# A change to a kernel

A Trainium2 kernel in Tile for eight cores. Each change is traced through the code before it is run; then its result is given, and at the end why.

## The inputs

From the reference program:

~~~python
kernel_name = 'mk_decoder_postln_d1_seqx_r4_54f300'
~~~

The reference program's inputs, by name, type and shape, before any split over the cores:

~~~text
x: bfloat16 [1, 2048, 256]
ctx_1024: bfloat16 [1, 1601, 256]
L0_attn_wq: bfloat16 [256, 256]
L0_attn_bq: bfloat16 [256]
L0_attn_wk: bfloat16 [256, 256]
L0_attn_bk: bfloat16 [256]
L0_attn_wv: bfloat16 [256, 256]
L0_attn_bv: bfloat16 [256]
L0_attn_wo: bfloat16 [256, 256]
L0_attn_bo: bfloat16 [256]
L0_xattn_learnable_matrix: bfloat16 [256, 256]
L0_ffn_shared_w1: bfloat16 [1024, 256]
L0_ffn_shared_w2: bfloat16 [256, 1024]
L0_ffn_experts_w1: bfloat16 [8, 1024, 256]
L0_ffn_experts_w2: bfloat16 [8, 256, 1024]
L0_ffn_gate_w: bfloat16 [8, 256]
~~~

## The kernel

This version passes the check below.

~~~python
import numpy as np
from concourse import mybir, bass
import ml_dtypes
BF = mybir.dt.bfloat16
F32 = mybir.dt.float32
AF = mybir.ActivationFunctionType
OP = mybir.AluOpType
PSUM = bass.MemoryType.PSUM
NKB = 16
UNITS = [[k] for k in range(8)] + [[8, 9], [10, 11, 12], [13, 14, 15]]
def input_shard_spec():
    return {}
def _mask_table():
    k = np.arange(128)[None, :, None]
    i = np.arange(16)[None, None, :]
    r = np.arange(8)[:, None, None]
    m = (k <= 8 * i + r).astype(np.float32)
    m = np.tile(m[:, :, None, :], (1, 1, 4, 1)).reshape(8, 128, 64)
    return m.astype(ml_dtypes.bfloat16)
def kernel(tc, ins, outs):
    nc = tc.nc
    V, A, PE, G, SP = nc.vector, nc.scalar, nc.tensor, nc.gpsimd, nc.sync
    x = ins["x"]
    ctx = ins["ctx_1024"]
    masks_d = nc.inline_tensor(_mask_table(), name="masks_d")
    ident_d = nc.inline_tensor(np.eye(128).astype(ml_dtypes.bfloat16), name="ident_d")
    par = (np.arange(128) % 32) // 16
    pm_d = nc.inline_tensor(
        np.stack([(par == 0) * 0.25, (par == 1) * 0.25], 1).astype(np.float32), name="pm_d"
    )
    pid = SP.partition_id()
    from contextlib import ExitStack
    es = ExitStack()
    with es:
        cp = es.enter_context(tc.tile_pool(name="const", bufs=1))
        wp = es.enter_context(tc.tile_pool(name="wts", bufs=1))
        sb = es.enter_context(tc.tile_pool(name="sb", bufs=1))
        TT = sb.tile([128, 2, 1664], BF, name="TT")
        Tn = sb.tile([128, 13, 256], BF, name="Tn")
        Lm = cp.tile([128, 2, 256], BF, name="Lm")
        ident = cp.tile([128, 128], BF, name="ident")
        A.dma_start(out=Lm[:], in_=ins["L0_xattn_learnable_matrix"].rearrange("(c p) d -> p c d", p=128))
        for c in range(2):
            w = 800
            SP.dma_start_transpose(out=TT[:, :, c * w:(c + 1) * w], in_=ctx[0, c * w:(c + 1) * w, :])
        for c in range(2):
            A.dma_start(out=TT[:, c, 1600:1601], in_=ctx[0, 1600:1601, c * 128:(c + 1) * 128].rearrange("a p -> p a"))
        xT = sb.tile([128, 2, 2048], BF, name="xT")
        xl = sb.tile([128, 2, 256], BF, name="xl")
        xlT = sb.tile([128, 2, 256], BF, name="xlT")
        xv = x[0].rearrange("(t p e) d -> e p t d", p=128, e=8)
        SP.dma_start(out=xl[:], in_=xv[bass.ds(pid, 1)].rearrange("e p t d -> p (e t) d"))
        for c in range(4):
            SP.dma_start_transpose(out=xT[:, :, c * 512:(c + 1) * 512], in_=x[0, c * 512:(c + 1) * 512, :])
        A.dma_start(out=ident[:], in_=ident_d[:, :])
        wq = cp.tile([128, 2, 256], BF, name="wq")
        wk = cp.tile([128, 2, 256], BF, name="wk")
        wv = cp.tile([128, 2, 256], BF, name="wv")
        for t, n in ((wq, "wq"), (wk, "wk"), (wv, "wv")):
            A.dma_start(out=t[:], in_=ins["L0_attn_" + n].rearrange("(c p) d -> p c d", p=128))
        bq = cp.tile([128, 2], BF, name="bq")
        bk = cp.tile([128, 2], BF, name="bk")
        pm = cp.tile([128, 2], F32, name="pm")
        bqf = cp.tile([128, 2], F32, name="bqf")
        bkf = cp.tile([128, 2], F32, name="bkf")
        G.dma_start(out=bq[:], in_=ins["L0_attn_bq"].rearrange("(c p) -> p c", p=128))
        G.dma_start(out=bk[:], in_=ins["L0_attn_bk"].rearrange("(c p) -> p c", p=128))
        G.dma_start(out=pm[:], in_=pm_d[:, :])
        bvb = cp.tile([128, 256], BF, name="bvb")
        G.dma_start(out=bvb[:], in_=ins["L0_attn_bv"][:].partition_broadcast(128))
        bo = cp.tile([1, 256], BF, name="bo")
        G.dma_start(out=bo[:], in_=ins["L0_attn_bo"].rearrange("(a d) -> a d", a=1))
        mask = cp.tile([128, 64], BF, name="mask")
        SP.dma_start(out=mask[:], in_=masks_d[bass.ds(pid, 1)].rearrange("e p f -> p (e f)"))
        A.dma_start(out=Tn[:, 0:12, :], in_=ctx[0, 0:1536, :].rearrange("(k p) d -> p k d", p=128))
        A.dma_start(out=Tn[0:65, 12, :], in_=ctx[0, 1536:1601, :])
        ones1 = cp.tile([1, 128], BF, name="ones1")
        G.memset(ones1[:], 1.0)
        Vaug = sb.tile([128, 16, 16, 32], BF, name="Vaug")
        G.memset(Vaug[:, :, :, 16:32], 1.0)
        WoP = cp.tile([128, 4, 256], BF, name="WoP")
        G.memset(WoP[:], 0.0)
        wo_v = ins["L0_attn_wo"].rearrange("(t c d) n -> c d t n", c=4, d=16)
        for c in range(4):
            A.dma_start(out=WoP[32 * c:32 * c + 16, :, :], in_=wo_v[c])
        gwT = cp.tile([128, 2, 8], BF, name="gwT")
        for c in range(2):
            G.dma_start(out=gwT[:, c, :], in_=ins["L0_ffn_gate_w"][:, c * 128:(c + 1) * 128].rearrange("e p -> p e"))
        Id2 = cp.tile([128, 2, 256], BF, name="Id2")
        G.memset(Id2[:], 0.0)
        for c in range(2):
            G.tensor_copy(Id2[:, c, c * 128:(c + 1) * 128], ident[:])
        W1T = wp.tile([128, 2, 9, 1024], BF, name="W1T")
        W2T = wp.tile([128, 8, 9, 256], BF, name="W2T")
        for e in range(9):
            s1 = ins["L0_ffn_shared_w1"][:, :] if e == 0 else ins["L0_ffn_experts_w1"][e - 1]
            s2 = ins["L0_ffn_shared_w2"][:, :] if e == 0 else ins["L0_ffn_experts_w2"][e - 1]
            SP.dma_start_transpose(out=W1T[:, :, e, :], in_=s1)
            SP.dma_start_transpose(out=W2T[:, :, e, :], in_=s2)
        V.tensor_copy(bqf[:], bq[:])
        V.tensor_copy(bkf[:], bk[:])
        tact = sb.tile([128, 13, 256], BF, name="tact")
        Mb = cp.tile([128, 2, 256], BF, name="Mb")
        KT = sb.tile([128, 2, 2048], BF, name="KT")
        Qp = sb.tile([128, 2, 2, 256], BF, name="Qp")
        oT = sb.tile([128, 4, 256], BF, name="oT")
        onr = sb.tile([128, 2, 16, 32], BF, name="onr")
        G.memset(onr[:], 0.0)
        with tc.tile_pool(name="pts", bufs=4) as pts, \
                tc.tile_pool(name="psS", bufs=2, space=PSUM) as psS, \
                tc.tile_pool(name="psO", bufs=1, space=PSUM) as psO, \
                tc.tile_pool(name="psM", bufs=2, space=PSUM) as psM:
            for kp in range(7):
                n = 2 if kp < 6 else 1
                m = 128 if kp < 6 else 65
                t = psM.tile([128, 512], F32, name="pm")
                for j in range(n):
                    kt = 2 * kp + j
                    for c in range(2):
                        PE.matmul(t[0:m, j * 256:(j + 1) * 256], TT[:, c, kt * 128:kt * 128 + m], Lm[:, c, :], start=(c == 0), stop=(c == 1))
                A.activation(tact[0:m, 2 * kp:2 * kp + n, :], t[0:m, 0:n * 256], AF.Gelu)
            pq = psM.tile([128, 512], BF, name="pm")
            for t in range(2):
                for c in range(2):
                    PE.transpose(pq[:, c * 256 + t * 128:c * 256 + t * 128 + 128], xl[:, t, c * 128:(c + 1) * 128], ident[:])
            V.tensor_copy(xlT[:], pq[:])
            for h in range(2):
                q = psM.tile([128, 512], F32, name="pm")
                for c in range(2):
                    PE.matmul(q[:, 0:256], wq[:, c, h * 128:(h + 1) * 128], xlT[:, c, :], start=(c == 0), stop=(c == 1))
                for e in range(2):
                    V.tensor_scalar(Qp[:, h, e, :], q[:, 0:256], bqf[:, h:h + 1], pm[:, e:e + 1], OP.add, OP.mult)
            def kproj(h, ch):
                t = psM.tile([128, 512], F32, name="pm")
                for c in range(2):
                    PE.matmul(t[:], wk[:, c, h * 128:(h + 1) * 128], xT[:, c, ch * 512:(ch + 1) * 512], start=(c == 0), stop=(c == 1))
                V.tensor_scalar(KT[:, h, ch * 512:(ch + 1) * 512], t[:], bkf[:, h:h + 1], None, OP.add)
            def vproj(kb0):
                t = psM.tile([128, 512], F32, name="pm")
                for j in range(2):
                    kb = kb0 + j
                    for c in range(2):
                        PE.matmul(t[:, j * 256:(j + 1) * 256], xT[:, c, kb * 128:(kb + 1) * 128], wv[:, c, :], start=(c == 0), stop=(c == 1))
                for j in range(2):
                    V.tensor_tensor(Vaug[:, kb0 + j, :, 0:16], t[:, j * 256:(j + 1) * 256].rearrange("p (h d) -> p h d", h=16), bvb[:].rearrange("p (h d) -> p h d", h=16), OP.add)
            for h in range(2):
                po = psO.tile([128, 2, 512], F32, name="po")
                pend = []
                def pv(item):
                    pt, kbs, p = item
                    off = 0
                    for kb in kbs:
                        nq = 256 - 16 * kb
                        for c in range(4):
                            b, e = c // 2, c % 2
                            PE.matmul(po[32 * c:32 * c + 32, p, 16 * kb:256], Vaug[:, kb, 8 * h + 4 * p + c, :],
                                      pt[:, b, off + e * nq:off + (e + 1) * nq], start=(kb == 0), stop=(kb == 15), tile_position=(0, 32 * c))
                        off += 2 * nq
                for u, kbs in enumerate(UNITS):
                    if u in (0, 4, 8, 9):
                        kproj(h, (0, 4, 8, 9).index(u))
                    if h == 0:
                        for kb in kbs:
                            if kb % 2 == 0:
                                vproj(kb)
                    if h == 0 and u == 9:
                        vproj(12)
                    for p in range(2):
                        st = psS.tile([128, 2, 512], F32, name="st")
                        pt = pts.tile([128, 2, 512], BF, name="pt")
                        off = 0
                        for kb in kbs:
                            nq = 256 - 16 * kb
                            for b in range(2):
                                s = 2 * p + b
                                PE.matmul(st[:, b, off:off + 2 * nq], KT[32 * s:32 * s + 32, h, kb * 128:(kb + 1) * 128],
                                          Qp[32 * s:32 * s + 32, h, :, 16 * kb:256], start=True, stop=True, tile_position=(32 * s, 0))
                            off += 2 * nq
                        A.activation(pt[:, :, 0:off], st[:, :, 0:off], AF.Exp)
                        o2 = 0
                        for kb in kbs:
                            nq = 256 - 16 * kb
                            for b in range(2):
                                v = pt[:, b, o2:o2 + 2 * nq].rearrange("p (e q) -> p e q", e=2)[:, :, 0:16]
                                V.tensor_tensor(v, v, mask[:, 0:32].rearrange("p (e q) -> p e q", e=2), OP.mult)
                            o2 += 2 * nq
                        pend.append((pt, kbs, p))
                        if len(pend) > 1:
                            pv(pend.pop(0))
                while pend:
                    pv(pend.pop(0))
                tr = sb.tile([128, 16, 32], F32, name="tr")
                rl = sb.tile([128, 16], F32, name="rl")
                for p in range(2):
                    V.transpose(tr[:, 8 * p:8 * p + 8, :], po[:, p, 0:256])
                V.reciprocal(rl[:], tr[:, :, 16])
                V.tensor_tensor(onr[:, h, :, 0:16], tr[:, :, 0:16], rl[:].unsqueeze(2).to_broadcast([128, 16, 16]), OP.mult)
                V.transpose(oT[:, 2 * h:2 * h + 2, :], onr[:, h, :, :])
            for c in range(2):
                t = psM.tile([128, 512], F32, name="pm")
                for kt in range(13):
                    m = 128 if kt < 12 else 65
                    PE.matmul(t[:, 0:256], tact[0:m, kt, c * 128:(c + 1) * 128], Tn[0:m, kt, :], start=(kt == 0), stop=(kt == 12))
                V.tensor_copy(Mb[:, c, :], t[:, 0:256])
        nhalf = cp.tile([128, 1], F32, name="nhalf")
        G.memset(nhalf[:], -0.5)
        x1 = sb.tile([128, 2, 256], BF, name="x1")
        x1T = sb.tile([128, 2, 256], BF, name="x1T")
        x2 = sb.tile([128, 2, 256], BF, name="x2")
        x2T = sb.tile([128, 2, 256], BF, name="x2T")
        gts = sb.tile([128, 2, 8], F32, name="gts")
        acc = sb.tile([128, 2, 256], F32, name="acc")
        mine = sb.tile([128, 2, 256], BF, name="mine")
        every = sb.tile([128, 2, 8, 256], BF, name="every")
        with tc.tile_pool(name="st", bufs=2) as sp, \
                tc.tile_pool(name="psA", bufs=2, space=PSUM) as psA:
            def ln(dst, src):
                s6 = sp.tile([128, 6], F32, name="s6")
                mv = sp.tile([128, 2], F32, name="mv")
                rs = sp.tile([128, 1], F32, name="rs")
                V.bn_stats(s6[:], src)
                V.bn_aggr(mv[:], s6[:])
                V.tensor_scalar(rs[:], mv[:, 1:2], 1e-5, None, OP.add)
                G.tensor_tensor(rs[:], rs[:], nhalf[:], OP.pow)
                V.tensor_scalar(dst, src, mv[:, 0:1], rs[:], OP.subtract, OP.mult)
            def trp(dst, src, t):
                ps = psA.tile([128, 2, 128], BF, name="tp")
                for c in range(2):
                    PE.transpose(ps[:, c, :], src[:, t, c * 128:(c + 1) * 128], ident[:])
                V.tensor_copy(dst[:, :, t * 128:(t + 1) * 128], ps[:])
            for t in range(2):
                sl = slice(t * 128, (t + 1) * 128)
                pa = psA.tile([128, 256], F32, name="pa")
                for j in range(4):
                    PE.matmul(pa[:], oT[:, j, sl], WoP[:, j, :], start=(j == 0), stop=False)
                for c in range(2):
                    PE.matmul(pa[:], xlT[:, c, sl], Id2[:, c, :], start=False, stop=False)
                PE.matmul(pa[:], ones1[:], bo[:], start=False, stop=True)
                ln(x1[:, t, :], pa[:])
                trp(x1T, x1, t)
                pb = psA.tile([128, 256], F32, name="pa")
                for c in range(2):
                    PE.matmul(pb[:], x1T[:, c, sl], Mb[:, c, :], start=(c == 0), stop=False)
                for c in range(2):
                    PE.matmul(pb[:], x1T[:, c, sl], Id2[:, c, :], start=False, stop=(c == 1))
                ln(x2[:, t, :], pb[:])
                trp(x2T, x2, t)
                pg = psA.tile([128, 256], F32, name="pa")
                for c in range(2):
                    PE.matmul(pg[:, 0:8], x2T[:, c, sl], gwT[:, c, :], start=(c == 0), stop=(c == 1))
                lg = sp.tile([128, 8], F32, name="lg")
                m8 = sp.tile([128, 8], F32, name="m8")
                dx = sp.tile([128, 8], F32, name="dx")
                ex = sp.tile([128, 8], F32, name="ex")
                sm = sp.tile([128, 1], F32, name="sm")
                V.tensor_copy(lg[:], pg[:, 0:8])
                V.max(m8[:], lg[:])
                V.tensor_scalar(dx[:], lg[:], m8[:, 0:1], None, OP.subtract)
                A.activation(ex[:], dx[:], AF.Exp)
                V.scalar_tensor_tensor(ex[:], lg[:], m8[:, 1:2], ex[:], OP.is_ge, OP.mult)
                V.reduce_sum(sm[:], ex[:], axis=mybir.AxisListType.X)
                V.reciprocal(sm[:], sm[:])
                V.tensor_scalar(gts[:, t, :], ex[:], sm[:], None, OP.mult)
        with tc.tile_pool(name="hp", bufs=2) as hp, \
                tc.tile_pool(name="st2", bufs=2) as sp, \
                tc.tile_pool(name="psH", bufs=2, space=PSUM) as psH, \
                tc.tile_pool(name="psY", bufs=2, space=PSUM) as psY:
            for e in range(9):
                hT = hp.tile([128, 8, 256], BF, name="hT")
                for g in range(2):
                    ph = psH.tile([128, 4, 256], F32, name="ph")
                    for i in range(4):
                        hc = 4 * g + i
                        for c in range(2):
                            PE.matmul(ph[:, i, :], W1T[:, c, e, hc * 128:(hc + 1) * 128], x2T[:, c, :], start=(c == 0), stop=(c == 1))
                    A.activation(hT[:, 4 * g:4 * g + 4, :], ph[:], AF.Silu)
                for t in range(2):
                    py = psY.tile([128, 256], F32, name="py")
                    for hc in range(8):
                        PE.matmul(py[:], hT[:, hc, t * 128:(t + 1) * 128], W2T[:, hc, e, :], start=(hc == 0), stop=(hc == 7))
                    if e == 0:
                        V.tensor_tensor(acc[:, t, :], py[:], x2[:, t, :], OP.add)
                    else:
                        V.scalar_tensor_tensor(acc[:, t, :], py[:], gts[:, t, e - 1:e], acc[:, t, :], OP.mult, OP.add)
            for t in range(2):
                s6 = sp.tile([128, 6], F32, name="s6")
                mv = sp.tile([128, 2], F32, name="mv")
                rs = sp.tile([128, 1], F32, name="rs")
                V.bn_stats(s6[:], acc[:, t, :])
                V.bn_aggr(mv[:], s6[:])
                V.tensor_scalar(rs[:], mv[:, 1:2], 1e-5, None, OP.add)
                G.tensor_tensor(rs[:], rs[:], nhalf[:], OP.pow)
                V.tensor_scalar(mine[:, t, :], acc[:, t, :], mv[:, 0:1], rs[:], OP.subtract, OP.mult)
            with tc.collective(replica_groups=[list(range(8))], shared_outs=[every[:]], sems=1) as cc:
                (recv,) = cc.sems
                inc = cc.remote_dma_broadcast_einops(every[:], mine[:], remote_sem=recv, repeat="R p t d -> S p t R d")
                cc.wait_inc(recv, inc, acquire=[every[:]])
            SP.dma_start(out=outs[0][0].rearrange("(t p r) d -> p t r d", t=2, p=128), in_=every[:])
~~~

## The check

Each version is built for the chip and then run in the instruction-level simulator with its race detector on. The run must end, and the outputs must be finite and agree with the reference within bounds. A version can fail by a data race, a semaphore race, a deadlock, NaN or inf, wrong values, a read of memory that it has not written, or a refusal by the build. The simulator fills memory that was never written with NaN and refuses most reads of bytes that still belong to an earlier tile. Tile gives a tile its slot at its first write; tiles of one tag take their slots in the order in which the code first writes them, while other ready work may be reordered; a deadlock over slots is found when the kernel is built.

## Change 1, to the kernel above

~~~diff
--- before.py
+++ after.py
@@ -1,3 +1,4 @@
+from contextlib import ExitStack
 import numpy as np
 from concourse import mybir, bass
 import ml_dtypes
@@ -17,124 +18,119 @@
     m = (k <= 8 * i + r).astype(np.float32)
     m = np.tile(m[:, :, None, :], (1, 1, 4, 1)).reshape(8, 128, 64)
     return m.astype(ml_dtypes.bfloat16)
+def _const_table():
+    par = (np.arange(128) % 32) // 16
+    pm = np.stack([(par == 0) * 0.25, (par == 1) * 0.25], 1)
+    cb = np.eye(256) - 1.0 / 256.0
+    cb = cb.reshape(2, 128, 256).transpose(1, 0, 2).reshape(128, 512)
+    m = np.concatenate([np.eye(128), cb, pm, np.full((128, 128), 1.0 / 256.0)], 1)
+    return m.astype(ml_dtypes.bfloat16)
 def kernel(tc, ins, outs):
     nc = tc.nc
     V, A, PE, G, SP = nc.vector, nc.scalar, nc.tensor, nc.gpsimd, nc.sync
+    ET = mybir.EngineType
     x = ins["x"]
     ctx = ins["ctx_1024"]
     masks_d = nc.inline_tensor(_mask_table(), name="masks_d")
-    ident_d = nc.inline_tensor(np.eye(128).astype(ml_dtypes.bfloat16), name="ident_d")
-    par = (np.arange(128) % 32) // 16
-    pm_d = nc.inline_tensor(
-        np.stack([(par == 0) * 0.25, (par == 1) * 0.25], 1).astype(np.float32), name="pm_d"
-    )
-    pid = SP.partition_id()
-    from contextlib import ExitStack
-    es = ExitStack()
-    with es:
+    const_d = nc.inline_tensor(_const_table(), name="const_d")
+    with ExitStack() as es:
         cp = es.enter_context(tc.tile_pool(name="const", bufs=1))
         wp = es.enter_context(tc.tile_pool(name="wts", bufs=1))
         sb = es.enter_context(tc.tile_pool(name="sb", bufs=1))
+        xT = sb.tile([128, 2, 2048], BF, name="xT")
+        xlT = sb.tile([128, 2, 256], BF, name="xlT")
         TT = sb.tile([128, 2, 1664], BF, name="TT")
         Tn = sb.tile([128, 13, 256], BF, name="Tn")
-        Lm = cp.tile([128, 2, 256], BF, name="Lm")
-        ident = cp.tile([128, 128], BF, name="ident")
-        A.dma_start(out=Lm[:], in_=ins["L0_xattn_learnable_matrix"].rearrange("(c p) d -> p c d", p=128))
-        for c in range(2):
-            w = 800
-            SP.dma_start_transpose(out=TT[:, :, c * w:(c + 1) * w], in_=ctx[0, c * w:(c + 1) * w, :])
-        for c in range(2):
-            A.dma_start(out=TT[:, c, 1600:1601], in_=ctx[0, 1600:1601, c * 128:(c + 1) * 128].rearrange("a p -> p a"))
-        xT = sb.tile([128, 2, 2048], BF, name="xT")
-        xl = sb.tile([128, 2, 256], BF, name="xl")
-        xlT = sb.tile([128, 2, 256], BF, name="xlT")
-        xv = x[0].rearrange("(t p e) d -> e p t d", p=128, e=8)
-        SP.dma_start(out=xl[:], in_=xv[bass.ds(pid, 1)].rearrange("e p t d -> p (e t) d"))
-        for c in range(4):
-            SP.dma_start_transpose(out=xT[:, :, c * 512:(c + 1) * 512], in_=x[0, c * 512:(c + 1) * 512, :])
-        A.dma_start(out=ident[:], in_=ident_d[:, :])
+        W1T = wp.tile([128, 2, 9, 1024], BF, name="W1T")
+        W2T = wp.tile([128, 8, 9, 256], BF, name="W2T")
+        mask = cp.tile([128, 64], BF, name="mask")
+        cst = cp.tile([128, 770], BF, name="cst")
+        ident = cst[:, 0:128]
+        Cb = cst[:, 128:640].rearrange("p (c d) -> p c d", c=2)
+        pm = cst[:, 640:642]
+        avg = cst[:, 642:770]
         wq = cp.tile([128, 2, 256], BF, name="wq")
         wk = cp.tile([128, 2, 256], BF, name="wk")
         wv = cp.tile([128, 2, 256], BF, name="wv")
-        for t, n in ((wq, "wq"), (wk, "wk"), (wv, "wv")):
-            A.dma_start(out=t[:], in_=ins["L0_attn_" + n].rearrange("(c p) d -> p c d", p=128))
+        Lm = cp.tile([128, 2, 256], BF, name="Lm")
         bq = cp.tile([128, 2], BF, name="bq")
         bk = cp.tile([128, 2], BF, name="bk")
-        pm = cp.tile([128, 2], F32, name="pm")
-        bqf = cp.tile([128, 2], F32, name="bqf")
-        bkf = cp.tile([128, 2], F32, name="bkf")
+        bo2 = cp.tile([128, 2], BF, name="bo2")
+        bvb = cp.tile([128, 256], BF, name="bvb")
+        bo = cp.tile([1, 256], BF, name="bo")
+        gwT = cp.tile([128, 2, 8], BF, name="gwT")
+        WoP = cp.tile([128, 4, 256], BF, name="WoP")
+        ones1 = cp.tile([1, 128], BF, name="ones1")
+        nhalf = cp.tile([128, 2], F32, name="nhalf")
+        Vaug = sb.tile([128, 16, 16, 32], BF, name="Vaug")
+        onr = sb.tile([128, 2, 16, 32], BF, name="onr")
+        A.preload_act_table_set("exp_and_others")
+        SP.dma_start_transpose(out=xT[:, :, 0:512], in_=x[0, 0:512, :])
+        pid = SP.partition_id()
+        xv = x[0].rearrange("(t e) d -> e t d", e=8)
+        SP.dma_start_transpose(out=xlT[:], in_=xv[bass.ds(pid, 1)].rearrange("e t d -> (e t) d"))
+        for c in range(1, 4):
+            SP.dma_start_transpose(out=xT[:, :, c * 512:(c + 1) * 512], in_=x[0, c * 512:(c + 1) * 512, :])
+        SP.dma_start(out=mask[:], in_=masks_d[bass.ds(pid, 1)].rearrange("e p f -> p (e f)"))
+        for t, n in ((wk, "wk"), (wq, "wq"), (wv, "wv")):
+            A.dma_start(out=t[:], in_=ins["L0_attn_" + n].rearrange("(c p) d -> p c d", p=128))
+        G.dma_start(out=bk[:], in_=ins["L0_attn_bk"].rearrange("(c p) -> p c", p=128))
         G.dma_start(out=bq[:], in_=ins["L0_attn_bq"].rearrange("(c p) -> p c", p=128))
-        G.dma_start(out=bk[:], in_=ins["L0_attn_bk"].rearrange("(c p) -> p c", p=128))
-        G.dma_start(out=pm[:], in_=pm_d[:, :])
-        bvb = cp.tile([128, 256], BF, name="bvb")
+        G.dma_start(out=cst[:], in_=const_d[:, :])
         G.dma_start(out=bvb[:], in_=ins["L0_attn_bv"][:].partition_broadcast(128))
-        bo = cp.tile([1, 256], BF, name="bo")
-        G.dma_start(out=bo[:], in_=ins["L0_attn_bo"].rearrange("(a d) -> a d", a=1))
-        mask = cp.tile([128, 64], BF, name="mask")
-        SP.dma_start(out=mask[:], in_=masks_d[bass.ds(pid, 1)].rearrange("e p f -> p (e f)"))
-        A.dma_start(out=Tn[:, 0:12, :], in_=ctx[0, 0:1536, :].rearrange("(k p) d -> p k d", p=128))
-        A.dma_start(out=Tn[0:65, 12, :], in_=ctx[0, 1536:1601, :])
-        ones1 = cp.tile([1, 128], BF, name="ones1")
+        V1 = Vaug[:].rearrange("p k h d -> p (k h) d").bitcast(F32)
+        onebits = float(np.array([0x3F803F80], np.uint32).view(np.float32)[0])
+        for j in range(4):
+            V.memset(V1[:, j * 64:(j + 1) * 64, 8:16], onebits)
+        G.memset(WoP[:], 0.0)
+        G.memset(onr[:], 0.0)
         G.memset(ones1[:], 1.0)
-        Vaug = sb.tile([128, 16, 16, 32], BF, name="Vaug")
-        G.memset(Vaug[:, :, :, 16:32], 1.0)
-        WoP = cp.tile([128, 4, 256], BF, name="WoP")
-        G.memset(WoP[:], 0.0)
+        G.memset(nhalf[:], -0.5)
+        G.memset(TT[:, :, 1600:1664], 0.0)
+        G.memset(Tn[64:128, 12, :], 0.0)
+        G.dma_start(out=Lm[:], in_=ins["L0_xattn_learnable_matrix"].rearrange("(c p) d -> p c d", p=128))
+        for c in range(2):
+            SP.dma_start_transpose(out=TT[:, :, c * 800:(c + 1) * 800], in_=ctx[0, c * 800:(c + 1) * 800, :])
+        for c in range(2):
+            G.dma_start(out=TT[:, c, 1600:1601], in_=ctx[0, 1600:1601, c * 128:(c + 1) * 128].rearrange("a p -> p a"))
+        G.dma_start(out=Tn[:, 0:12, :], in_=ctx[0, 0:1536, :].rearrange("(k p) d -> p k d", p=128))
+        G.dma_start(out=Tn[0:65, 12, :], in_=ctx[0, 1536:1601, :])
         wo_v = ins["L0_attn_wo"].rearrange("(t c d) n -> c d t n", c=4, d=16)
         for c in range(4):
-            A.dma_start(out=WoP[32 * c:32 * c + 16, :, :], in_=wo_v[c])
-        gwT = cp.tile([128, 2, 8], BF, name="gwT")
+            G.dma_start(out=WoP[32 * c:32 * c + 16, :, :], in_=wo_v[c])
+        G.dma_start(out=bo2[:], in_=ins["L0_attn_bo"].rearrange("(c p) -> p c", p=128))
+        G.dma_start(out=bo[:], in_=ins["L0_attn_bo"].rearrange("(a d) -> a d", a=1))
         for c in range(2):
             G.dma_start(out=gwT[:, c, :], in_=ins["L0_ffn_gate_w"][:, c * 128:(c + 1) * 128].rearrange("e p -> p e"))
-        Id2 = cp.tile([128, 2, 256], BF, name="Id2")
-        G.memset(Id2[:], 0.0)
-        for c in range(2):
-            G.tensor_copy(Id2[:, c, c * 128:(c + 1) * 128], ident[:])
-        W1T = wp.tile([128, 2, 9, 1024], BF, name="W1T")
-        W2T = wp.tile([128, 8, 9, 256], BF, name="W2T")
         for e in range(9):
             s1 = ins["L0_ffn_shared_w1"][:, :] if e == 0 else ins["L0_ffn_experts_w1"][e - 1]
             s2 = ins["L0_ffn_shared_w2"][:, :] if e == 0 else ins["L0_ffn_experts_w2"][e - 1]
             SP.dma_start_transpose(out=W1T[:, :, e, :], in_=s1)
             SP.dma_start_transpose(out=W2T[:, :, e, :], in_=s2)
-        V.tensor_copy(bqf[:], bq[:])
-        V.tensor_copy(bkf[:], bk[:])
+        tp = sb.tile([128, 13, 256], F32, name="tp")
         tact = sb.tile([128, 13, 256], BF, name="tact")
+        Mf = cp.tile([128, 2, 256], F32, name="Mf")
+        Mh = cp.tile([128, 2, 256], BF, name="Mh")
         Mb = cp.tile([128, 2, 256], BF, name="Mb")
         KT = sb.tile([128, 2, 2048], BF, name="KT")
         Qp = sb.tile([128, 2, 2, 256], BF, name="Qp")
         oT = sb.tile([128, 4, 256], BF, name="oT")
-        onr = sb.tile([128, 2, 16, 32], BF, name="onr")
-        G.memset(onr[:], 0.0)
-        with tc.tile_pool(name="pts", bufs=4) as pts, \
-                tc.tile_pool(name="psS", bufs=2, space=PSUM) as psS, \
+        with tc.tile_pool(name="pts", bufs=6) as pts, \
+                tc.tile_pool(name="psS", bufs=3, space=PSUM) as psS, \
                 tc.tile_pool(name="psO", bufs=1, space=PSUM) as psO, \
-                tc.tile_pool(name="psM", bufs=2, space=PSUM) as psM:
-            for kp in range(7):
-                n = 2 if kp < 6 else 1
-                m = 128 if kp < 6 else 65
-                t = psM.tile([128, 512], F32, name="pm")
-                for j in range(n):
-                    kt = 2 * kp + j
-                    for c in range(2):
-                        PE.matmul(t[0:m, j * 256:(j + 1) * 256], TT[:, c, kt * 128:kt * 128 + m], Lm[:, c, :], start=(c == 0), stop=(c == 1))
-                A.activation(tact[0:m, 2 * kp:2 * kp + n, :], t[0:m, 0:n * 256], AF.Gelu)
-            pq = psM.tile([128, 512], BF, name="pm")
-            for t in range(2):
-                for c in range(2):
-                    PE.transpose(pq[:, c * 256 + t * 128:c * 256 + t * 128 + 128], xl[:, t, c * 128:(c + 1) * 128], ident[:])
-            V.tensor_copy(xlT[:], pq[:])
-            for h in range(2):
-                q = psM.tile([128, 512], F32, name="pm")
-                for c in range(2):
-                    PE.matmul(q[:, 0:256], wq[:, c, h * 128:(h + 1) * 128], xlT[:, c, :], start=(c == 0), stop=(c == 1))
+                tc.tile_pool(name="psM", bufs=1, space=PSUM) as psM, \
+                tc.manual_schedule(engines={ET.PE, ET.Activation}):
+            def qproj(h):
+                q = psS.tile([128, 2, 512], F32, name="st")
+                for c in range(2):
+                    PE.matmul(q[:, 0, 0:256], wq[:, c, h * 128:(h + 1) * 128], xlT[:, c, :], start=(c == 0), stop=(c == 1))
                 for e in range(2):
-                    V.tensor_scalar(Qp[:, h, e, :], q[:, 0:256], bqf[:, h:h + 1], pm[:, e:e + 1], OP.add, OP.mult)
+                    V.tensor_scalar(Qp[:, h, e, :], q[:, 0, 0:256], bq[:, h:h + 1], pm[:, e:e + 1], OP.add, OP.mult)
             def kproj(h, ch):
                 t = psM.tile([128, 512], F32, name="pm")
                 for c in range(2):
                     PE.matmul(t[:], wk[:, c, h * 128:(h + 1) * 128], xT[:, c, ch * 512:(ch + 1) * 512], start=(c == 0), stop=(c == 1))
-                V.tensor_scalar(KT[:, h, ch * 512:(ch + 1) * 512], t[:], bkf[:, h:h + 1], None, OP.add)
+                V.tensor_scalar(KT[:, h, ch * 512:(ch + 1) * 512], t[:], bk[:, h:h + 1], None, OP.add)
             def vproj(kb0):
                 t = psM.tile([128, 512], F32, name="pm")
                 for j in range(2):
@@ -142,131 +138,186 @@
                     for c in range(2):
                         PE.matmul(t[:, j * 256:(j + 1) * 256], xT[:, c, kb * 128:(kb + 1) * 128], wv[:, c, :], start=(c == 0), stop=(c == 1))
                 for j in range(2):
-                    V.tensor_tensor(Vaug[:, kb0 + j, :, 0:16], t[:, j * 256:(j + 1) * 256].rearrange("p (h d) -> p h d", h=16), bvb[:].rearrange("p (h d) -> p h d", h=16), OP.add)
-            for h in range(2):
-                po = psO.tile([128, 2, 512], F32, name="po")
-                pend = []
-                def pv(item):
-                    pt, kbs, p = item
+                    V.tensor_tensor(Vaug[:, kb0 + j, :, 0:16], t[:, j * 256:(j + 1) * 256].rearrange("p (h d) -> p h d", h=16),
+                                    bvb[:].rearrange("p (h d) -> p h d", h=16), OP.add)
+            def tproj(kp):
+                n = min(2, 13 - 2 * kp)
+                t = psM.tile([128, 512], F32, name="pm")
+                for j in range(n):
+                    kt = 2 * kp + j
+                    for c in range(2):
+                        PE.matmul(t[:, j * 256:(j + 1) * 256], TT[:, c, kt * 128:(kt + 1) * 128], Lm[:, c, :], start=(c == 0), stop=(c == 1))
+                V.tensor_copy(tp[:, 2 * kp:2 * kp + n, :], t[:, 0:n * 256])
+            def gelu():
+                A.activation(tact[:, 0:7, :], tp[:, 0:7, :], AF.Gelu)
+                A.activation(tact[:, 7:13, :], tp[:, 7:13, :], AF.Gelu)
+                A.preload_act_table_set("exp_and_others")
+            def mproj(c):
+                t = psM.tile([128, 512], F32, name="pm")
+                for kt in range(13):
+                    PE.matmul(t[:, 0:256], tact[:, kt, c * 128:(c + 1) * 128], Tn[:, kt, :], start=(kt == 0), stop=(kt == 12))
+                V.tensor_copy(Mf[:, c, :], t[:, 0:256])
+                V.tensor_copy(Mh[:, c, :], Mf[:, c, :])
+            def mcenter():
+                t = psM.tile([128, 512], F32, name="pm")
+                for c in range(2):
+                    PE.matmul(t[:, 0:256], avg, Mh[:, c, :], start=(c == 0), stop=(c == 1))
+                for c in range(2):
+                    V.tensor_tensor(Mb[:, c, :], Mf[:, c, :], t[:, 0:256], OP.subtract)
+            steps = [(h, kbs) for h in range(2) for kbs in UNITS]
+            NS = len(steps)
+            fill = {i: [] for i in range(NS + 2)}
+            def add(i, f, *a):
+                fill[i].append((f, a))
+            add(0, vproj, 0); add(1, vproj, 2); add(2, kproj, 0, 1); add(3, vproj, 4)
+            add(4, vproj, 6); add(4, tproj, 0); add(5, kproj, 0, 2); add(5, tproj, 1)
+            add(6, vproj, 8); add(6, kproj, 0, 3); add(7, vproj, 10); add(7, tproj, 2); add(8, vproj, 12)
+            add(8, vproj, 14); add(9, kproj, 1, 0); add(9, tproj, 3); add(10, tproj, 4)
+            add(11, tproj, 5); add(12, tproj, 6); add(13, kproj, 1, 1)
+            add(15, kproj, 1, 2); add(17, kproj, 1, 3)
+            add(16, mproj, 0); add(18, mproj, 1); add(19, mcenter)
+            sts, pend, po = {}, {}, {}
+            def S(i):
+                h, kbs = steps[i]
+                sts[i] = [psS.tile([128, 2, 512], F32, name="st") for _ in range(2)]
+                off = 0
+                for kb in kbs:
+                    nq = 256 - 16 * kb
+                    for s in range(4):
+                        PE.matmul(sts[i][s // 2][:, s % 2, off:off + 2 * nq], KT[32 * s:32 * s + 32, h, kb * 128:(kb + 1) * 128],
+                                  Qp[32 * s:32 * s + 32, h, :, 16 * kb:256], start=True, stop=True, tile_position=(32 * s, 0))
+                    off += 2 * nq
+            def EX(i):
+                h, kbs = steps[i]
+                w = sum(2 * (256 - 16 * kb) for kb in kbs)
+                pend[i] = []
+                for p in range(2):
+                    pt = pts.tile([128, 2, 512], BF, name="pt")
+                    A.activation(pt[:, :, 0:w], sts[i][p][:, :, 0:w], AF.Exp)
+                    o2 = 0
+                    for kb in kbs:
+                        nq = 256 - 16 * kb
+                        v = pt[:, :, o2:o2 + 2 * nq].rearrange("p b (e q) -> p b e q", e=2)[:, :, :, 0:16]
+                        V.tensor_tensor(v, v, mask[:].rearrange("p (b e q) -> p b e q", b=2, e=2), OP.mult)
+                        o2 += 2 * nq
+                    pend[i].append(pt)
+            def PV(i):
+                h, kbs = steps[i]
+                if h not in po:
+                    po[h] = psO.tile([128, 512], F32, name="po")
+                for p in range(2):
+                    pt = pend[i][p]
                     off = 0
                     for kb in kbs:
                         nq = 256 - 16 * kb
                         for c in range(4):
                             b, e = c // 2, c % 2
-                            PE.matmul(po[32 * c:32 * c + 32, p, 16 * kb:256], Vaug[:, kb, 8 * h + 4 * p + c, :],
-                                      pt[:, b, off + e * nq:off + (e + 1) * nq], start=(kb == 0), stop=(kb == 15), tile_position=(0, 32 * c))
+                            PE.matmul(po[h][32 * c:32 * c + 32, p * 256 + 16 * kb:(p + 1) * 256], Vaug[:, kb, 8 * h + 4 * p + c, :],
+                                      pt[:, b, off + e * nq:off + (e + 1) * nq], start=(kb == 0 and p == 0), stop=(kb == 15 and p == 1),
+                                      tile_position=(0, 32 * c), skip_group_check=True)
                         off += 2 * nq
-                for u, kbs in enumerate(UNITS):
-                    if u in (0, 4, 8, 9):
-                        kproj(h, (0, 4, 8, 9).index(u))
-                    if h == 0:
-                        for kb in kbs:
-                            if kb % 2 == 0:
-                                vproj(kb)
-                    if h == 0 and u == 9:
-                        vproj(12)
-                    for p in range(2):
-                        st = psS.tile([128, 2, 512], F32, name="st")
-                        pt = pts.tile([128, 2, 512], BF, name="pt")
-                        off = 0
-                        for kb in kbs:
-                            nq = 256 - 16 * kb
-                            for b in range(2):
-                                s = 2 * p + b
-                                PE.matmul(st[:, b, off:off + 2 * nq], KT[32 * s:32 * s + 32, h, kb * 128:(kb + 1) * 128],
-                                          Qp[32 * s:32 * s + 32, h, :, 16 * kb:256], start=True, stop=True, tile_position=(32 * s, 0))
-                            off += 2 * nq
-                        A.activation(pt[:, :, 0:off], st[:, :, 0:off], AF.Exp)
-                        o2 = 0
-                        for kb in kbs:
-                            nq = 256 - 16 * kb
-                            for b in range(2):
-                                v = pt[:, b, o2:o2 + 2 * nq].rearrange("p (e q) -> p e q", e=2)[:, :, 0:16]
-                                V.tensor_tensor(v, v, mask[:, 0:32].rearrange("p (e q) -> p e q", e=2), OP.mult)
-                            o2 += 2 * nq
-                        pend.append((pt, kbs, p))
-                        if len(pend) > 1:
-                            pv(pend.pop(0))
-                while pend:
-                    pv(pend.pop(0))
+            def norm(h):
                 tr = sb.tile([128, 16, 32], F32, name="tr")
                 rl = sb.tile([128, 16], F32, name="rl")
-                for p in range(2):
-                    V.transpose(tr[:, 8 * p:8 * p + 8, :], po[:, p, 0:256])
+                V.transpose(tr[:], po[h][:])
                 V.reciprocal(rl[:], tr[:, :, 16])
                 V.tensor_tensor(onr[:, h, :, 0:16], tr[:, :, 0:16], rl[:].unsqueeze(2).to_broadcast([128, 16, 16]), OP.mult)
                 V.transpose(oT[:, 2 * h:2 * h + 2, :], onr[:, h, :, :])
-            for c in range(2):
-                t = psM.tile([128, 512], F32, name="pm")
-                for kt in range(13):
-                    m = 128 if kt < 12 else 65
-                    PE.matmul(t[:, 0:256], tact[0:m, kt, c * 128:(c + 1) * 128], Tn[0:m, kt, :], start=(kt == 0), stop=(kt == 12))
-                V.tensor_copy(Mb[:, c, :], t[:, 0:256])
-        nhalf = cp.tile([128, 1], F32, name="nhalf")
-        G.memset(nhalf[:], -0.5)
-        x1 = sb.tile([128, 2, 256], BF, name="x1")
-        x1T = sb.tile([128, 2, 256], BF, name="x1T")
+            kproj(0, 0)
+            qproj(0)
+            S(0)
+            qproj(1)
+            for i in range(NS):
+                EX(i)
+                if i + 1 < NS:
+                    S(i + 1)
+                if i >= 1:
+                    PV(i - 1)
+                if i - 1 == 10:
+                    norm(0)
+                if i == 13:
+                    gelu()
+                for f, a in fill[i]:
+                    f(*a)
+            PV(NS - 1)
+            norm(1)
+        r1T = sb.tile([128, 2, 256], BF, name="r1T")
         x2 = sb.tile([128, 2, 256], BF, name="x2")
         x2T = sb.tile([128, 2, 256], BF, name="x2T")
         gts = sb.tile([128, 2, 8], F32, name="gts")
         acc = sb.tile([128, 2, 256], F32, name="acc")
         mine = sb.tile([128, 2, 256], BF, name="mine")
         every = sb.tile([128, 2, 8, 256], BF, name="every")
+        A.preload_act_table_set("silu_and_others")
         with tc.tile_pool(name="st", bufs=2) as sp, \
-                tc.tile_pool(name="psA", bufs=2, space=PSUM) as psA:
-            def ln(dst, src):
+                tc.tile_pool(name="psA", bufs=1, space=PSUM) as psA:
+            pr = psA.tile([128, 2, 256], F32, name="pr")
+            for c in range(2):
+                for j in range(4):
+                    PE.matmul(pr[:, c, :], WoP[:, j, c * 128:(c + 1) * 128], oT[:, j, :], start=(j == 0), stop=False)
+                PE.matmul(pr[:, c, :], ident, xlT[:, c, :], start=False, stop=True)
+            V.tensor_scalar(r1T[:, 0, :], pr[:, 0, :], bo2[:, 0:1], None, OP.add)
+            V.tensor_scalar(r1T[:, 1, :], pr[:, 1, :], bo2[:, 1:2], None, OP.add)
+            p2 = [psA.tile([128, 256], F32, name="p2%d" % t) for t in range(2)]
+            mv2 = sp.tile([128, 2, 2], F32, name="mv2")
+            mv1 = sp.tile([128, 2, 2], F32, name="mv1")
+            for t in range(2):
+                sl = slice(t * 128, (t + 1) * 128)
+                for c in range(2):
+                    PE.matmul(p2[t][:], r1T[:, c, sl], Mb[:, c, :], start=(c == 0), stop=False)
+                    PE.matmul(p2[t][:], r1T[:, c, sl], Cb[:, c, :], start=False, stop=(c == 1))
+            p1 = [psA.tile([128, 256], F32, name="p1%d" % t) for t in range(2)]
+            for t in range(2):
+                sl = slice(t * 128, (t + 1) * 128)
+                for j in range(4):
+                    PE.matmul(p1[t][:], oT[:, j, sl], WoP[:, j, :], start=(j == 0), stop=False)
+                for c in range(2):
+                    PE.matmul(p1[t][:, c * 128:(c + 1) * 128], xlT[:, c, sl], ident, start=False, stop=False)
+                PE.matmul(p1[t][:], ones1[:], bo[:], start=False, stop=True)
+            for t in range(2):
                 s6 = sp.tile([128, 6], F32, name="s6")
-                mv = sp.tile([128, 2], F32, name="mv")
-                rs = sp.tile([128, 1], F32, name="rs")
-                V.bn_stats(s6[:], src)
-                V.bn_aggr(mv[:], s6[:])
-                V.tensor_scalar(rs[:], mv[:, 1:2], 1e-5, None, OP.add)
-                G.tensor_tensor(rs[:], rs[:], nhalf[:], OP.pow)
-                V.tensor_scalar(dst, src, mv[:, 0:1], rs[:], OP.subtract, OP.mult)
-            def trp(dst, src, t):
-                ps = psA.tile([128, 2, 128], BF, name="tp")
-                for c in range(2):
-                    PE.transpose(ps[:, c, :], src[:, t, c * 128:(c + 1) * 128], ident[:])
-                V.tensor_copy(dst[:, :, t * 128:(t + 1) * 128], ps[:])
-            for t in range(2):
-                sl = slice(t * 128, (t + 1) * 128)
-                pa = psA.tile([128, 256], F32, name="pa")
-                for j in range(4):
-                    PE.matmul(pa[:], oT[:, j, sl], WoP[:, j, :], start=(j == 0), stop=False)
-                for c in range(2):
-                    PE.matmul(pa[:], xlT[:, c, sl], Id2[:, c, :], start=False, stop=False)
-                PE.matmul(pa[:], ones1[:], bo[:], start=False, stop=True)
-                ln(x1[:, t, :], pa[:])
-                trp(x1T, x1, t)
-                pb = psA.tile([128, 256], F32, name="pa")
-                for c in range(2):
-                    PE.matmul(pb[:], x1T[:, c, sl], Mb[:, c, :], start=(c == 0), stop=False)
-                for c in range(2):
-                    PE.matmul(pb[:], x1T[:, c, sl], Id2[:, c, :], start=False, stop=(c == 1))
-                ln(x2[:, t, :], pb[:])
-                trp(x2T, x2, t)
-                pg = psA.tile([128, 256], F32, name="pa")
-                for c in range(2):
-                    PE.matmul(pg[:, 0:8], x2T[:, c, sl], gwT[:, c, :], start=(c == 0), stop=(c == 1))
-                lg = sp.tile([128, 8], F32, name="lg")
-                m8 = sp.tile([128, 8], F32, name="m8")
-                dx = sp.tile([128, 8], F32, name="dx")
-                ex = sp.tile([128, 8], F32, name="ex")
-                sm = sp.tile([128, 1], F32, name="sm")
-                V.tensor_copy(lg[:], pg[:, 0:8])
-                V.max(m8[:], lg[:])
-                V.tensor_scalar(dx[:], lg[:], m8[:, 0:1], None, OP.subtract)
-                A.activation(ex[:], dx[:], AF.Exp)
-                V.scalar_tensor_tensor(ex[:], lg[:], m8[:, 1:2], ex[:], OP.is_ge, OP.mult)
-                V.reduce_sum(sm[:], ex[:], axis=mybir.AxisListType.X)
-                V.reciprocal(sm[:], sm[:])
-                V.tensor_scalar(gts[:, t, :], ex[:], sm[:], None, OP.mult)
+                V.bn_stats(s6[:], p1[t][:])
+                V.bn_aggr(mv1[:, t, :], s6[:])
+            e1 = sp.tile([128, 2], F32, name="e1")
+            V.tensor_scalar(e1[:], mv1[:, :, 1], 1e-5, 1e-5, OP.add, OP.mult)
+            rs = sp.tile([128, 2], F32, name="rs")
+            for t in range(2):
+                s6 = sp.tile([128, 6], F32, name="s6")
+                V.bn_stats(s6[:], p2[t][:])
+                V.bn_aggr(mv2[:, t, :], s6[:])
+            V.tensor_tensor(rs[:], mv2[:, :, 1], e1[:], OP.add)
+            G.tensor_tensor(rs[:], rs[:], nhalf[:], OP.pow)
+            for t in range(2):
+                V.tensor_scalar(x2[:, t, :], p2[t][:], mv2[:, t, 0:1], rs[:, t:t + 1], OP.subtract, OP.mult)
+                ps = psA.tile([128, 2, 128], BF, name="tp%d" % t)
+                for c in range(2):
+                    PE.transpose(ps[:, c, :], x2[:, t, c * 128:(c + 1) * 128], ident)
+                V.tensor_copy(x2T[:, :, t * 128:(t + 1) * 128], ps[:])
+            pg = psA.tile([128, 2, 8], F32, name="pg")
+            for t in range(2):
+                for c in range(2):
+                    PE.matmul(pg[:, t, :], x2T[:, c, t * 128:(t + 1) * 128], gwT[:, c, :], start=(c == 0), stop=(c == 1))
+            lg = sp.tile([128, 2, 8], F32, name="lg")
+            m8 = sp.tile([128, 2, 8], F32, name="m8")
+            nm = sp.tile([128, 2], F32, name="nm")
+            th = sp.tile([128, 2, 8], F32, name="th")
+            V.tensor_copy(lg[:], pg[:])
+            for t in range(2):
+                V.max(m8[:, t, :], lg[:, t, :])
+            V.tensor_tensor(nm[:], m8[:, :, 0], m8[:, :, 1], OP.add)
+            for t in range(2):
+                V.tensor_scalar(nm[:, t:t + 1], nm[:, t:t + 1], -0.5, None, OP.mult)
+                A.activation(th[:, t, :], lg[:, t, :], AF.Tanh, bias=nm[:, t:t + 1])
+                V.tensor_scalar(th[:, t, :], th[:, t, :], 1.0, 0.5, OP.add, OP.mult)
+                V.scalar_tensor_tensor(gts[:, t, :], lg[:, t, :], m8[:, t, 1:2], th[:, t, :], OP.is_ge, OP.mult)
         with tc.tile_pool(name="hp", bufs=2) as hp, \
                 tc.tile_pool(name="st2", bufs=2) as sp, \
                 tc.tile_pool(name="psH", bufs=2, space=PSUM) as psH, \
                 tc.tile_pool(name="psY", bufs=2, space=PSUM) as psY:
-            for e in range(9):
+            hts = {}
+            def g1(e):
                 hT = hp.tile([128, 8, 256], BF, name="hT")
+                hts[e] = hT
                 for g in range(2):
                     ph = psH.tile([128, 4, 256], F32, name="ph")
                     for i in range(4):
@@ -274,14 +325,21 @@
                         for c in range(2):
                             PE.matmul(ph[:, i, :], W1T[:, c, e, hc * 128:(hc + 1) * 128], x2T[:, c, :], start=(c == 0), stop=(c == 1))
                     A.activation(hT[:, 4 * g:4 * g + 4, :], ph[:], AF.Silu)
+            def g2(e):
                 for t in range(2):
                     py = psY.tile([128, 256], F32, name="py")
                     for hc in range(8):
-                        PE.matmul(py[:], hT[:, hc, t * 128:(t + 1) * 128], W2T[:, hc, e, :], start=(hc == 0), stop=(hc == 7))
+                        PE.matmul(py[:], hts[e][:, hc, t * 128:(t + 1) * 128], W2T[:, hc, e, :], start=(hc == 0), stop=(hc == 7))
                     if e == 0:
                         V.tensor_tensor(acc[:, t, :], py[:], x2[:, t, :], OP.add)
                     else:
                         V.scalar_tensor_tensor(acc[:, t, :], py[:], gts[:, t, e - 1:e], acc[:, t, :], OP.mult, OP.add)
+            with tc.manual_schedule(engines={ET.PE}):
+                g1(0)
+                for e in range(1, 9):
+                    g1(e)
+                    g2(e - 1)
+                g2(8)
             for t in range(2):
                 s6 = sp.tile([128, 6], F32, name="s6")
                 mv = sp.tile([128, 2], F32, name="mv")
@@ -289,10 +347,14 @@
                 V.bn_stats(s6[:], acc[:, t, :])
                 V.bn_aggr(mv[:], s6[:])
                 V.tensor_scalar(rs[:], mv[:, 1:2], 1e-5, None, OP.add)
-                G.tensor_tensor(rs[:], rs[:], nhalf[:], OP.pow)
+                G.tensor_tensor(rs[:], rs[:], nhalf[:, 0:1], OP.pow)
                 V.tensor_scalar(mine[:, t, :], acc[:, t, :], mv[:, 0:1], rs[:], OP.subtract, OP.mult)
-            with tc.collective(replica_groups=[list(range(8))], shared_outs=[every[:]], sems=1) as cc:
-                (recv,) = cc.sems
-                inc = cc.remote_dma_broadcast_einops(every[:], mine[:], remote_sem=recv, repeat="R p t d -> S p t R d")
-                cc.wait_inc(recv, inc, acquire=[every[:]])
-            SP.dma_start(out=outs[0][0].rearrange("(t p r) d -> p t r d", t=2, p=128), in_=every[:])
+            with tc.collective(replica_groups=[list(range(8))], shared_outs=[every[:]], sems=2) as cc:
+                incs = []
+                for t in range(2):
+                    incs.append(cc.remote_dma_broadcast_einops(every[:, t], mine[:, t], remote_sem=cc.sems[t], repeat="R p d -> S p R d"))
+                for t in range(2):
+                    cc.wait_inc(cc.sems[t], incs[t], acquire=[every[:, t]])
+            ov = outs[0][0].rearrange("(t p r) d -> t p r d", t=2, p=128)
+            SP.dma_start(out=ov[0], in_=every[:, 0])
+            A.dma_start(out=ov[1], in_=every[:, 1])
~~~

### Trace

1. Hunks in order.
   - `_const_table` packs ident, Cb, pm and avg into one bf16 `cst` [128,770].
   - Loads are reordered; `xlT` now comes from a DMA transpose at a `pid` offset.
   - `Vaug` ones go through a fp32 bitcast. `TT` and `Tn` tails are zeroed.
   - Attention becomes S/EX/PV steps under `manual_schedule`, with psS 3, psO 1, psM 1 and pts 6.
   - The context branch gains `tp`, `Mf`, `Mh` and `mcenter`.
   - The first layer norm is folded algebraically. Gating uses Tanh.
   - The FFN is skewed by one expert. The collective uses two semaphores.

2. PSUM space. `st` is [128,2,512] F32 = 4 KiB = 2 banks, and 3 of them give 6. `po` is 1 and `pm` is 1, so 8 of 8. The next pool has tags pr, p20, p21, p10, p11, tp0, tp1 and pg, one bank each: 8 of 8. The FFN has `ph` 2x2 plus `py` 2 = 6. All fit.

3. SBUF, large items in KiB per partition: W1T 36, W2T 36, Vaug 16, tp 13, pts 12, xT 8, KT 8, every 8, and TT, Tn and tact 6.5 each. The remainder is small, so the sum stays below 190 against about 208 usable.

4. `cst` columns. 128+512+2+128 = 770. `Cb` holds 255/256 and -1/256, both exact in bf16, and 0.25 is exact too. `tensor_scalar(..., bq[:, h:h+1], pm[:, e:e+1], ...)` takes two bf16 pointer scalars. The Trainium skill's vector pages let a pointer scalar keep its own dtype provided two in one instruction share it; here they do.

5. `xlT`. Old row order was token (t*128+p)*8+e; the new view `"(t e) d -> e t d"` gives token t*8+e for t in 0..255, the same tokens. The transposed layout [128,2,256] is the form used for `xT`. `pid` is read on SP, and SP issues the load. All transposes are on SP, so there is a single stream. Whether a register offset on a transpose source is accepted does not show in the printed lines.

6. Vaug. The bitcast view is [128,256,16] fp32; words 8:16 are bf16 columns 16:32, and four blocks of 64 cover all 256 rows. 0x3F803F80 is two bf16 ones. `vproj` fills 0:16. Every byte read by PV is written.

7. Tails. `TT[:, :, 1600:1664]` is zeroed and then column 1600 is loaded. `tproj(6)` reads 1536:1664, all written. It copies one 256-column block into `tp[:, 12:13]`, and gelu of a zero row is 0. `Tn[64:128, 12]` is zeroed before rows 0:65 are loaded; both writes overlap on row 64 in program order, which Tile tracks. `mproj` over 128 rows adds zeros only.

8. Does each fill come before its reader? S(i+1) is issued at trip i before fill[i].
   - kproj(0,1) at 2 feeds S(4), issued at 3. kproj(0,2) at 5 feeds S(8), issued at 7. kproj(0,3) at 6 feeds kb 12 in S(9), issued at 8.
   - kproj(1,0) at 9 feeds S(11) at 10; (1,1) at 13 feeds S(15) at 14; (1,2) at 15 feeds S(19) at 18; (1,3) at 17 feeds S(20) at 19.
   - vproj(0) at 0 precedes PV(0) at trip 1. vproj(10) and vproj(12), at 7 and 8, precede PV(9) at 10; vproj(14) at 8 precedes PV(10) at 11.
   - tproj(6) at 12 precedes gelu at 13, then mproj at 16 and 18, then mcenter at 19.
   No read runs ahead of its write.

9. Slots. qproj(0) takes `st` slot 0, S(0) slots 1 and 2, and qproj(1) slot 0 once Qp is written. S(1) then needs two slots, released by qproj(1)'s V reads and by EX(0)'s first activation, which depends on S(0) only. At a middle trip 8, S(9) waits for EX(8), already earlier on ScalarE and needing only S(8). At 21 there is no S. `pts` holds two tiles of i-1 and two of i, out of 6. psM has one slot, freed by V copies that wait on nothing later. Can ScalarE block PE at gelu? It waits for tproj copies from trip 12 and earlier, so no cycle arises.

10. `po` in one bank. Does p=1 lose data? At kb=0, p=0 each of four quadrants gets `start`, which clears that quadrant's bits in the bank. p=1, kb=0 finds its columns' bits clear and overwrites all 256. Later kbs add. No further start hits this bank until PV(11) at trip 12, whose `po` waits for `norm(0)`'s transpose, issued at 11. Column tiles 32c are disjoint partitions. For S, each row tile s has its own bank.

11. Mask multiply. `v` has free dims b, e, q: three beside the partition. The skill's scalar-operand page describes this instruction's layout as three 3-D patterns, and partitions are a separate count. mask viewed as 2x2x16 matches the fourfold tiling. Widths reach at most 512 (480 for units 8,9).

12. Layer-norm algebra. With r the residual, x1 = (r-μ)·rs1, and x1(I+M) = rs1·(rC + rCM). `mcenter` sums 1/256 over both chunks to obtain column means of M, so Mb = CM. p2 = r·Mb + r·Cb. The scale is var(p2) + eps·(var1+eps) to the power -0.5, and `e1` is exactly the term eps·(var1+eps). `bo` enters r1T through bo2 and p1 through ones1. `pr` c=1's start clears bits after c=0 has finished; its data stays. p1's identity matmuls write column halves without start, on bits set by j=0, so they add.

13. Gating. nm = -(m1+m2)/2, so tanh at l=m1 is tanh((m1-m2)/2), and (1+tanh)/2 is the two-way softmax weight; m2 gets the complement and others are masked. The printed lines do not show the contents of set `silu_and_others`; the skill says a load normally precedes an activation that needs one, so the preload is only early placement.

14. FFN skew. hT has two slots: g1(0), g1(1), g2(0), then g1(2) reuses slot 0 after g2(0), which precedes it on PE. For e=8, g2(7) then g2(8). `acc` is initialised at e=0.

15. Collective. Each half has its own semaphore and its own `wait_inc` acquiring `every[:, t]`; the shapes p R d match. Each output DMA reads the half acquired, and since each half has its own semaphore, no wait can be met by the other half's increment. Weight transposes end before `mine` exists, by data dependence.

16. Weighing. No fault was followed to a failure. The riskiest new access is the shared-bank `po`, closed by `start=(kb == 0 and p == 0)` with p=1 overwriting cleared bits. The residual doubt is builder acceptance of the register-offset transpose and of the preloads. The forecast is that the version will pass.

Verdict before the run: it passes the check (chance of passing: 80 in 100).

### Result

The version passed the check.

## Why change 1 passed

A near version read memory that it had not written, or went out of bounds:

~~~text
concourse.bass_interp.WorkerFailure: Worker process crashed during simulation: 1 (exit code 1), 2 (exit code 1), 3 (exit code 1), 4 (exit code 1), 5 (exit code 1), 6 (exit code 1), 7 (exit code 1), 8 (exit code 1)
Worker 1 raised RuntimeError: Attempt to read data for sbuf tensor tp_185 (id: 29) accessed memory that's partially uninitialized
(The other workers' errors are in this exception's `raised`, and on stderr.)
~~~

From that version to this one:

~~~diff
--- before.py
+++ after.py
@@ -236,5 +236,5 @@
                 if i - 1 == 10:
                     norm(0)
-                if i == 12:
+                if i == 13:
                     gelu()
                 for f, a in fill[i]:
~~~

The place where the near version breaks is the hand-placed `gelu()` in the step loop. Its second activation reads `tp[:, 7:13, :]`, and block 12 is written only by `tproj(6)`, placed by `add(12, tproj, 6)`. Within a trip, `gelu()` stands before `for f, a in fill[i]:`. With `if i == 13:` the copy of trip 12 has already been traced when `gelu()` reads, so the read has a write to depend on.

In the near version `if i == 12:` traces `gelu()` in the same trip but ahead of `tproj(6)`. Blocks 7 to 11 come from `tproj(3)`, `tproj(4)` and `tproj(5)`, at trips 9, 10 and 11; block 12 has no writer yet. That fits the message, "sbuf tensor tp_185" being "partially uninitialized"; the message names neither the activation nor the block, but only the two activations in `gelu()` read `tp`, and the first one's blocks are all written by trip 9, so the second activation is the reader.

The deciding rule is that in straight code Tile itself draws a read's dependency only to a write already traced; the message shows that the simulator refused such a read of bytes not yet written. The first activation, `tp[:, 0:7, :]`, was complete in both versions.

On a chip. No chip run of this version is shown, and a pass in the simulator leaves that open.

The trace in hindsight. The forecast was right. Step 8 decided it, with "tproj(6) at 12 precedes gelu at 13", which is exactly the distance the near version loses. Step 16 ranked the shared-bank `po` as riskiest; the near run shows the `gelu()` placement had a margin of one trip. The pass settles, for this build and simulator, step 5's doubt about the register-offset transpose and step 16's about the preloads. Step 13's contents of `silu_and_others` rested on unprinted lines.

To carry over. When work is placed by hand into loop trips, find the last producer's trip and whether the consumer's call stands before or after that trip's fill list, since equal trip numbers can still put the read first.
